# A change to a kernel

A Trainium2 kernel in raw Bass. Each change is traced through the code before it is run; then its result is given, and at the end why.

## The inputs

From the reference program:

~~~python
kernel_name = 'mk_conv_attn_hybrid_d2_conv_nhwc128_e7f0a8'
~~~

The reference program's inputs, by name, type and shape:

~~~text
x: float32 [4, 64, 64, 128]
L0_conv_w_qkv: float32 [128, 384]
L0_conv_w_out: float32 [128, 128]
L0_conv_b_out: float32 [128]
L1_attn_W_qkv: float32 [384, 128]
L1_attn_W_out: float32 [128, 128]
L1_attn_b_out: float32 [128]
L1_attn_gn_w: float32 [128]
L1_attn_gn_b: float32 [128]
L1_ffn_router_w: float32 [128, 8]
L1_ffn_router_b: float32 [8]
L1_ffn_expert_w: float32 [8, 128, 128]
L1_ffn_expert_b: float32 [8, 128]
~~~

## The kernel

This version passes the check below. Parts that the changes do not touch are left out, as marked.

~~~python
import numpy as np
import concourse.bass as bass
from concourse import mybir
from contextlib import ExitStack
F32 = mybir.dt.float32
F32R = mybir.dt.float32r
U32 = mybir.dt.uint32
I32 = mybir.dt.int32
ALU = mybir.AluOpType
ACT = mybir.ActivationFunctionType
X_AX = mybir.AxisListType.X
P = 128
B = 4
N = 64 * 64
C = 128
T = N // P
H = 4
D = C // H
CH = 512
NCH = N // CH
TPB = CH // P
# ... lines 22 to 24 left out
SCALE1 = D ** -0.5
# ... lines 26 to 31 left out
HEADS = (range(LEAD), range(LEAD, H))
PART = (slice(0, LEAD * CH), slice(LEAD * CH, H * CH))
# ... lines 34 to 55 left out
    if first:
        return [jt - LAG] if jt >= LAG else []
    if jt < LAG:
        return [jt - LAG]
    return [] if jt == LAG else [0] if jt == LAG + 1 else [1, 2] if jt == LAG + 2 else [jt - LAG]
def held_before(jt):
    return max(w for w in range(jt - 12, jt) if not aside(w % T) and slot(w % T) == slot(jt))
def adds_until(j):
    if j < 0:
        return adds_until(T + j) - ADDS
    return 2 if j in (0, 2) else 4 if j in (1, 3) else 2 * (3 + ADDED.index(j))
HALF = T // 2
HCH = NCH // 2
NDVE = EXPERTS // 2
EBUF = 3
# ... lines 71 to 77 stand in the diff
    out_v = out.rearrange("b y z c -> (b y z c)").rearrange("(b p n) -> b p n", b=B, p=P)
    ctx = ExitStack()
    with ctx:
        def sb(name, shape, dt=F32, stack=ctx):
            return stack.enter_context(nc.sbuf_tensor(name, shape, dt))
        def sem(name):
            return ctx.enter_context(nc.semaphore(name))
        def settle(engine):
            engine.sem_inc(s_settled, 1)
        X = sb("X", [P, T, C])
        XT = sb("XT", [P, N])
        Q = sb("Q", [P, N])
        K = sb("K", [P, N])
        V = sb("V", [P, T, C])
        KE = sb("KE", [P, 3 * N])
        EA = sb("EA", [P, 2, H * CH])
        RM = sb("RM", [P, H, CH])
        XN = sb("XN", [P, T, C])
# ... lines 96 to 101 stand in the diff
        DACC = RM[:, :, :].rearrange("p h n -> p (h n)")
        ZX = RM[:, :, :].rearrange("p (k t) n -> p k t n", k=2)
        WQKV = sb("WQKV", [P, 3 * C])
        WOUT0 = sb("WOUT0", [P, C])
        WR = sb("WR", [P, EXPERTS])
        RB = sb("RB", [P, EXPERTS])
        BO0 = sb("BO0", [P, C])
        BO1 = sb("BO1", [P, C])
        GNW = sb("GNW", [P, C])
        GNB = sb("GNB", [P, C])
        EB = sb("EB", [P, TPB, C])
        WEXP = sb("WEXP", [P, EXPERTS, C])
        WQKV1 = sb("WQKV1", [P, 3 * C])
        WOUT1 = sb("WOUT1", [P, C])
        CONST = sb("CONST", [P, 6 * P])
        IDENT = CONST[:, 0:P]
        GAVG = CONST[:, P:2 * P]
        ONES = CONST[:, 2 * P:3 * P]
        NEG = CONST[:, 3 * P:4 * P]
        BLOCK = CONST[:, 4 * P:5 * P]
        RANK = CONST[:, 5 * P:5 * P + EXPERTS]
        ST = sb("ST", [P, T, 6])
        MV = sb("MV", [P, 2])
# ... lines 125 to 130 left out
        SMALL = sb("SMALL", [P, 16])
        KSUM = sb("KSUM", [P, 2])
        SS = sb("SS", [P, 2, NCH])
        MXS = sb("MXS", [P, NCH])
        RT = sb("RT", [P, T])
        RU = sb("RU", [P, T])
        RA = sb("RA", [P, T])
        RY = sb("RY", [P, T])
        MEAN = sb("MEAN", [P, T])
        FLAG = sb("FLAG", [P, 2], I32)
        NIL = sb("NIL", [P, 2, 2])
        PVC = sb("PVC", [P, CH])
        REC = sb("REC", [P, CH])
        SMC = sb("SMC", [P, CH])
        Z2 = sb("Z2", [P, 2, 2 * C])
        NM = sb("NM", [P, T])
# ... lines 147 to 152 stand in the diff
        GB = sb("GB", [P, C])
        L = sb("L", [P, T, EXPERTS])
        OH = sb("OH", [P, T, EXPERTS])
        TK = sb("TK", [P, T, EXPERTS])
        GT = sb("GT", [P, T, EXPERTS])
        G32 = sb("G32", [P, T, 32])
        GTT = sb("GTT", [P, NCH, P])
        R1 = sb("R1", [P, 4, T])
        BK8 = ctx.enter_context(nc.psum_tensor("BK8", [P, 8, CH], F32))
        BK = [BK8[:, i, :] for i in range(8)]
        PV, SM = BK[6], BK[7]
        s_settled = sem("s_settled")
        s_cmean = sem("s_cmean")
        s_centred = sem("s_centred")
        s_const = sem("s_const")
# ... lines 168 to 174 left out
        s_pre = sem("s_pre")
        s_cst = sem("s_cst")
        s_gm = sem("s_gm")
        s_gn = sem("s_gn")
# ... lines 179 to 214 left out
        s_z_a = sem("s_z_a")
        s_zT = sem("s_zT")
        s_zc = sem("s_zc")
        s_k1 = sem("s_k1")
        s_k1c = sem("s_k1c")
        s_k1m = sem("s_k1m")
        s_k1x = sem("s_k1x")
        s_k1e = sem("s_k1e")
        s_v1 = sem("s_v1")
        s_v1c = sem("s_v1c")
        s_q1 = sem("s_q1")
        s_q1s = sem("s_q1s")
        s_q1e = sem("s_q1e")
        s_q1r = sem("s_q1r")
        s_q1n = sem("s_q1n")
# ... lines 230 to 239 stand in the diff
        s_route = sem("s_route")
        s_rt = sem("s_rt")
        s_rte = sem("s_rte")
        s_gate = sem("s_gate")
        s_gtT = sem("s_gtT")
        s_gtc = sem("s_gtc")
        s_ebm = sem("s_ebm")
        s_eba = sem("s_eba")
        s_ex = sem("s_ex")
        s_comb = sem("s_comb")
        s_zx = sem("s_zx")
        s_zs = sem("s_zs")
# ... lines 252 to 258 stand in the diff
        def nth_even(c):
# ... lines 260 to 266 stand in the diff
            return EA[:, jt // 4 % 2, PART[p]] if aside(jt) else E[:, slot(jt), PART[p]]
        def head_exps(jt, h):
            columns = slice(h * CH, (h + 1) * CH)
            return EA[:, jt // 4 % 2, columns] if aside(jt) else E[:, slot(jt), columns]
        def scored(tile, p):
            first = bank(tile, HEADS[p][0])
            return BK8[:, first:first + len(HEADS[p]), :]
        k_order = (*range(HCH, NCH), *range(HCH))
        q_order = (*range(1, NCH), 0)
        block = ctx.enter_context(nc.Block())
        @block.sync
        def _(sp):
            loads = [(WQKV[:, :], w_qkv0), (WOUT0[:, :], w_out0), (WR[:, :], router_w),
                     (RB[:, :], router_b.partition_broadcast(P)), (BO0[:, :], b_out0.partition_broadcast(P)),
                     (BO1[:, :], b_out1.partition_broadcast(P)), (GNW[:, :], gn_w.partition_broadcast(P)),
                     (GNB[:, :], gn_b.partition_broadcast(P)), (CONST[:, :], consts),
                     (WQKV1[:, :], w_qkvT), (WOUT1[:, :], w_outT),
# ... lines 284 to 287 left out
            for s in range(TPB):
                sp.dma_start(EB[32 * s:32 * s + EXPERTS, s, :], expert_b).then_inc(s_eb, 16)
            def load_x(b):
                for i in range(4):
                    part = slice(i * T // 4 * C, (i + 1) * T // 4 * C)
                    sp.dma_start(XN[:, :, :].rearrange("p t c -> p (t c)")[:, part], x_v[b, :, part]).then_inc(s_x_in[i], 16)
            def store(b):
                for i in range(4):
                    part = slice(i * T // 4 * C, (i + 1) * T // 4 * C)
# ... lines 297 to 308 left out
        def _(pool):
# ... lines 310 to 314 left out
            pool.wait_ge(s_eb, TPB * 16)
            for b in range(batches):
# ... lines 317 to 323 left out
                for i in range(4):
                    part = slice(i * T // 4, (i + 1) * T // 4)
# ... lines 326 to 378 left out
                for i, c in enumerate(q_order):
                    pool.wait_ge(s_q1r, b * NCH + i + 1)
                    q = QE[:, c * CH:(c + 1) * CH].rearrange("p (g d) -> p g d", d=D)
                    r = QSUM[:, c * TPB * H:(c + 1) * TPB * H].unsqueeze(2).to_broadcast([P, TPB * H, D])
                    nc.gpsimd.tensor_tensor(q, q, r, ALU.mult).then_inc(s_q1n, 1)
# ... lines 384 to 397 left out
        def _(act):
            act.sem_inc(s_pvc, 1)
            for b in range(batches):
                if b == 0:
                    act.wait_ge(s_gn, b + 1)
                    for c in range(1, NCH, 2):
                        act.wait_ge(s_xT, b * NCH + c)
                        nc.scalar.activation(XT[:, c * CH:(c + 1) * CH], BK[c], ACT.Identity,
                                             bias=SMALL[:, 13:14], scale=SMALL[:, 12:13]).then_inc(s_xn_act, 1)
                    for i, c in enumerate(pre_order):
# ... lines 408 to 410 left out
                for i, c in enumerate(pre_order):
# ... lines 412 to 419 left out
                    if c % 2:
                        nc.scalar.activation(Q[:, c * CH:(c + 1) * CH], BK[c], ACT.Copy).then_inc(s_qh, 1)
                for i, c in enumerate(pre_order):
                    act.wait_ge(s_proj, b * (3 * NCH) + 2 * NCH + i + 1)
                    nc.scalar.activation(V[:, c * TPB:(c + 1) * TPB, :].rearrange("p t c -> p (t c)"), BK[c],
                                         ACT.Copy).then_inc(s_v, 1)
                def copy_out(after):
                    act.wait_ge(s_pv, after * T + HEAD)
                    act.wait_ge(s_ot, after)
                    nc.scalar.activation(PVC[:, :], PV, ACT.Copy).then_inc(s_pvc, 1)
                def exponentials(c):
                    for s in range(STEPS):
# ... lines 432 to 434 left out
                        if s == 2 * LAG + 2 and c:
                            act.wait_ge(s_sum, b * NCH + c)
                            nc.scalar.activation(SMC[:, :], PV, ACT.Copy).then_inc(s_smc, 1)
# ... lines 438 to 451 left out
                def transposed(done, c):
                    act.wait_ge(s_zT, b * (2 * NCH) + done * NCH + c + 1)
                    nc.scalar.activation(XT[:, c * CH:(c + 1) * CH], BK[c], ACT.Copy).then_inc(s_zc, 1)
                def normed(half):
                    act.wait_ge(s_ln, b * 2 + half + 1)
                    chunks = range(half * HCH, (half + 1) * HCH)
                    for c in chunks[1::2]:
                        for t in range(c * TPB, (c + 1) * TPB):
                            last = nc.scalar.activation(Z[:, t * C:(t + 1) * C], X[:, t, :], ACT.Identity,
                                                        bias=NM[:, t:t + 1], scale=RY[:, t:t + 1])
                        last.then_inc(s_z_a, 1)
                    for c in chunks:
                        transposed(0, c)
                def keys(c):
# ... lines 466 to 472 stand in the diff
                    chunks = range(half * HCH, (half + 1) * HCH)
                    normed(half)
                    for c in chunks:
                        keys(c)
                    if half == 0:
                        for c in chunks:
                            values1(c)
                def q_exponentials(chunks):
                    for c in chunks:
# ... lines 482 to 491 stand in the diff
                    nc.scalar.activation(kh, kh, ACT.Exp, bias=SMALL[:, 8:9],
                                         accum_out=KSUM[:, half:half + 1]).then_inc(s_k1e, 1)
                q_exponentials([2])
                for i, c in enumerate(k_order):
                    act.wait_ge(s_kT, b * NCH + i + 1)
                    nc.scalar.activation(KT[:, c * CH:(c + 1) * CH], BK[1 + i % HCH], ACT.Copy).then_inc(s_kTc, 1)
                    if 3 + i < NCH:
# ... lines 499 to 505 stand in the diff
                    nc.scalar.activation(part, BK[c], ACT.Copy).then_inc(s_x1, 1)
                def ratios():
                    ratio = R1[:, 3, :]
                    act.wait_ge(s_rt, b + 1)
                    nc.scalar.activation(ratio, ratio, ACT.Exp).then_inc(s_rte, 1)
                for c in range(NCH):
                    transposed(1, c)
                following = b + 1 < batches
                if following:
                    act.wait_ge(s_gn, b + 2)
                    for i in range(NCH):
                        act.wait_ge(s_xT, (b + 1) * NCH + i + 1)
                        nc.scalar.activation(VT[:, i * CH:(i + 1) * CH], window_bank(i), ACT.Identity,
                                             bias=SMALL[:, 13:14], scale=SMALL[:, 12:13]).then_inc(s_xv, 1)
                    for i in range(NCH):
# ... lines 521 to 523 left out
                        nc.scalar.activation(K[:, i * CH:(i + 1) * CH], window_bank(NCH + i), ACT.Copy).then_inc(s_kev, 1)
# ... lines 525 to 527 left out
                for t in range(T):
# ... lines 529 to 531 left out
                    for e in range(NDVE, EXPERTS):
                        k = slice((e - NDVE) * C, (e - NDVE + 1) * C)
                        last = nc.scalar.activation(ZX[:, t // 2 % 2, t % 2, k], expert_bank(t, 1)[:, k], ACT.Copy,
                                                    scale=GT[:, t, e:e + 1])
                    last.then_inc(s_zx, 1)
                    if following and t % TPB == TPB - 1:
                        c = t // TPB
# ... lines 539 to 541 left out
        def _(dve):
            v = nc.vector
            def chain(done, before):
                n = [0]
                def link(instruction):
                    n[0] += 1
                    instruction.then_inc(done, 1)
                    dve.wait_ge(done, before + n[0])
                return link, n
# ... lines 551 to 558 left out
            def statistics(c):
                for t in range(c * TPB, (c + 1) * TPB):
                    last = v.bn_stats(ST[:, t, :], X[:, t, :])
                return last
            def deviations(mix_link, half):
                tiles = slice(half * HALF, (half + 1) * HALF)
                me, qe, mo, qo = (ST[:, tiles, i] for i in (1, 2, 4, 5))
                ra, rt, ru = RA[:, 0:HALF], RT[:, 0:HALF], RU[:, 0:HALF]
                v.tensor_tensor(ru, qe, qo, ALU.add)
                mix_link(v.tensor_tensor(ra, me, mo, ALU.subtract))
# ... lines 569 to 571 left out
                rsqrt(mix_link, RY[:, tiles], ra, HALF)
            def layernorm(mix_link, half, last):
                mix_link(last)
                tiles = slice(half * HALF, (half + 1) * HALF)
                me, qe, mo, qo = (ST[:, tiles, i] for i in (1, 2, 4, 5))
                mean, ra, rt, ru = MEAN[:, tiles], RA[:, 0:HALF], RT[:, 0:HALF], RU[:, 0:HALF]
                v.tensor_tensor(mean, me, mo, ALU.add)
                v.tensor_tensor(ru, qe, qo, ALU.add)
                mix_link(v.tensor_tensor(ra, me, mo, ALU.subtract))
# ... lines 581 to 584 left out
                rsqrt(mix_link, RY[:, tiles], ra, HALF)
                v.scalar_tensor_tensor(NM[:, tiles], mean, -1.0, RY[:, tiles], ALU.mult, ALU.mult).then_inc(s_ln, 1)
                for c in range(half * HCH, (half + 1) * HCH, 2):
                    for t in range(c * TPB, (c + 1) * TPB):
                        last = v.tensor_scalar(Z[:, t * C:(t + 1) * C], X[:, t, :], MEAN[:, t:t + 1], RY[:, t:t + 1],
                                               ALU.subtract, ALU.mult)
                    last.then_inc(s_z_d, 1)
            group_link, group_n = chain(s_group, 0)
            def group_statistics(g):
                return v.bn_stats(GST[:, g, :], XN[:, :, g * PER:(g + 1) * PER])
            def group_rows(last):
# ... lines 596 to 599 left out
                group_link(v.tensor_tensor(GD[:, :], me, mo, ALU.subtract))
# ... lines 601 to 622 left out
            for b in range(batches):
                def group_norm(nb):
                    dve.wait_ge(s_gm, nb * 3 + 2)
                    pre_link(v.tensor_scalar(RA[:, 0:1], group_bank(nb)[:, G + 1:G + 2], -1.0, 1e-5, ALU.mult, ALU.add))
                    rsqrt(pre_link, SMALL[:, 12:13], RA[:, 0:1], 1)
                    v.tensor_tensor(SMALL[:, 13:14], group_bank(nb)[:, G:G + 1], SMALL[:, 12:13],
                                    ALU.mult).then_inc(s_gn, 1)
                if b == 0:
                    pre_link, pre_n = chain(s_pre, 0)
# ... lines 632 to 637 left out
                    group_norm(0)
                    dve.wait_ge(s_gn, 1)
                    for c in pre_order[1::2]:
                        dve.wait_ge(s_xT, c or NCH)
                        v.tensor_scalar(XT[:, c * CH:(c + 1) * CH], BK[c], SMALL[:, 12:13], SMALL[:, 13:14],
                                        ALU.mult, ALU.add).then_inc(s_xn_dve, 1)
                def q_maximum(i):
                    c = pre_order[i]
                    dve.wait_ge(s_sq, b * NCH + i + 1)
                    return v.reduce_max(MXS[:, c:c + 1], SQ[:, 1, c * CH:(c + 1) * CH], X_AX)
                if b == 0:
                    for i, c in enumerate(pre_order):
# ... lines 650 to 653 left out
                for i, c in enumerate(pre_order):
# ... lines 655 to 659 left out
                pre_link(q_maximum(NCH - 1))
                v.reduce_max(RA[:, 2:3], MXS[:, :], X_AX)
                pre_link(v.reduce_sum(RA[:, 0:2], SS[:, :, :], X_AX))
                pre_link(v.tensor_scalar(RA[:, 0:3], RA[:, 0:3], 1e-24, None, ALU.max))
                rsqrt(pre_link, SMALL[:, 6:9], RA[:, 0:3], 3)
                v.tensor_tensor(SMALL[:, 9:10], SMALL[:, 6:7], SMALL[:, 7:8], ALU.mult)
                pre_link(v.tensor_tensor(SMALL[:, 10:11], SMALL[:, 7:8], SMALL[:, 8:9], ALU.mult))
                v.tensor_tensor(SMALL[:, 14:15], SMALL[:, 10:11], RA[:, 2:3], ALU.mult).then_inc(s_bound, 1)
                first, others = slice(0, CH), slice(CH, N)
                v.tensor_scalar(Q[:, first], Q[:, first], SMALL[:, 9:10], None, ALU.mult).then_inc(s_qs, 1)
                dve.wait_ge(s_gm, b * 3 + 3)
                pre_link(v.reduce_max(SMALL[0:1, 15:16], BK[0][0:1, 0:H], X_AX))
                limit = SCALE1 * safe_bound / SCALE0
                v.tensor_scalar(FLAG[0:1, 0:1], SMALL[0:1, 15:16], limit, None, ALU.is_gt)
                v.tensor_scalar(FLAG[0:1, 1:2], SMALL[0:1, 15:16], limit, 0.0, ALU.is_gt, ALU.is_equal).then_inc(s_flag, 1)
                dve.wait_ge(s_qh, b * (NCH // 2) + NCH // 2)
                v.tensor_scalar(Q[:, others], Q[:, others], SMALL[:, 9:10], None, ALU.mult).then_inc(s_qs, 1)
                dve.wait_ge(s_flag, b + 1)
                dve.wait_ge(s_bias, b * 4 + 1)
                assert pre_n[0] == PRE_LINKS, pre_n
# ... lines 680 to 703 left out
                def attend(c, safe):
# ... lines 705 to 730 left out
                    for i, jt in enumerate(ADDED):
# ... lines 732 to 768 left out
                mix_link, mix_n = chain(s_mix, b * MIX_LINKS)
                dve.wait_ge(s_bias, b * 4 + 4)
                def onto_x(ready, done, c):
                    dve.wait_ge(ready, b * NCH + c + 1)
                    part = X[:, c * TPB:(c + 1) * TPB, :].rearrange("p t c -> p (t c)")
# ... lines 774 to 788 left out
                def k_maxima(chunks):
                    for c in chunks:
                        dve.wait_ge(s_k1c, b * NCH + c + 1)
                        v.reduce_max(MXS[:, c:c + 1], K[:, c * CH:(c + 1) * CH], X_AX).then_inc(s_k1m, 1)
                def q_shifted(chunks):
                    for c in chunks:
                        g = slice(c * TPB * H, (c + 1) * TPB * H)
                        dve.wait_ge(s_q1, b * NCH + c + 1)
                        q = BK[c].rearrange("p (g d) -> p g d", d=D)
                        e = QE[:, c * CH:(c + 1) * CH].rearrange("p (g d) -> p g d", d=D)
                        mix_link(v.reduce_max(QM[:, g], q, X_AX))
                        v.tensor_tensor(e, q, QM[:, g].unsqueeze(2).to_broadcast([P, TPB * H, D]),
                                        ALU.subtract).then_inc(s_q1s, 1)
                def q_summed(places):
                    for c in q_order[places]:
                        g = slice(c * TPB * H, (c + 1) * TPB * H)
                        dve.wait_ge(s_q1e, b * NCH + c + 1)
                        mix_link(v.reduce_sum(QSUM[:, g], QE[:, c * CH:(c + 1) * CH].rearrange("p (g d) -> p g d", d=D), X_AX))
                        v.reciprocal(QSUM[:, g], QSUM[:, g]).then_inc(s_q1r, 1)
                k_maxima(range(HCH))
                q_shifted(range(HCH // 2))
                k_maxima(range(HCH, NCH))
# ... lines 811 to 855 stand in the diff
                        last = statistics(c)
                    mix_link(last)
                half_statistics(0)
                deviations(mix_link, 0)
                for c in range(HCH, NCH):
                    onto_x(s_y2, s_x1, c)
                def over(x2):
                    return x2.unsqueeze(2).to_broadcast([P, T, EXPERTS])
                rank = RANK.unsqueeze(1).to_broadcast([P, T, EXPERTS])
                first, other, top, ratio = (R1[:, i, :] for i in range(4))
                def logits(half):
                    tiles = slice(half * HALF, (half + 1) * HALF)
                    bank = BK[7 * half][:, 0:HALF * EXPERTS].rearrange("p (t e) -> p t e", e=EXPERTS)
                    dve.wait_ge(s_route, b * 2 + half + 1)
                    return v.tensor_tensor(L[:, tiles, :], bank,
                                           RY[:, tiles].unsqueeze(2).to_broadcast([P, HALF, EXPERTS]), ALU.mult)
                def one_hot(best, onehot):
                    mix_link(v.reduce_max(best, L[:, :, :], X_AX))
                    mix_link(v.tensor_tensor(onehot, L[:, :, :], over(best), ALU.is_equal))
                    mix_link(v.tensor_tensor(onehot, onehot, rank, ALU.mult))
                    mix_link(v.reduce_max(top, onehot, X_AX))
                    mix_link(v.tensor_tensor(onehot, rank, over(top), ALU.is_equal))
                def best_two():
# ... lines 879 to 883 left out
                    v.tensor_tensor(ratio, other, first, ALU.subtract).then_inc(s_rt, 1)
# ... lines 885 to 898 left out
                def combine(c):
                    part = X[:, c * TPB:(c + 1) * TPB, :].rearrange("p t c -> p (t c)")
# ... lines 901 to 903 left out
                    for t in range(c * TPB, (c + 1) * TPB):
# ... lines 905 to 922 left out
                assert mix_n[0] == MIX_LINKS, mix_n
        @block.tensor
        def _(pe):
            def mm(o, lhsT, rhs, start=True, stop=True, shared=False):
                return nc.tensor.matmul(o, lhsT, rhs, start=start, stop=stop, skip_group_check=shared)
            def transposes(dst, src, c):
                for t in range(c * TPB, (c + 1) * TPB):
                    last = nc.tensor.transpose(dst[:, (t % TPB) * P:(t % TPB + 1) * P], src(t), IDENT)
                return last
            def group_means(nb):
                pe.wait_ge(s_cst, nb * 2 + 1)
                mm(group_bank(nb)[:, 0:G], NEG, GM[:, :]).then_inc(s_gm, 1)
            def group_moments(nb):
                pe.wait_ge(s_cst, nb * 2 + 2)
                mm(group_bank(nb)[:, G:G + 1], GM4[:, :, :].rearrange("p g e -> p (g e)"), NEG[:, 0:1])
                mm(group_bank(nb)[:, G + 1:G + 2], GV4[:, :, :].rearrange("p g e -> p (g e)"), NEG[:, 0:1]).then_inc(s_gm, 1)
            pe.sem_inc(s_pv, HEAD)
            pe.wait_ge(s_const, 12 * 16)
            pe.wait_ge(s_eb, TPB * 16)
            for i in range(2):
                mm(BK[i], NEG, WEXP[:, i * NDVE:(i + 1) * NDVE, :].rearrange("p e c -> p (e c)"))
            mm(BK[2][:, 0:EXPERTS], NEG, WR[:, :]).then_inc(s_cmean, 1)
            pe.wait_ge(s_centred, 1)
            for b in range(batches):
# ... lines 947 to 950 left out
                if b == 0:
                    for c in pre_order:
                        if c == 1 or c and c % 2 == 0:
                            pe.wait_ge(s_x_in[c // 2], 16)
                        if c == 0:
                            group_means(0)
                            group_moments(0)
                            pe.wait_ge(s_gn, 1)
                        transposes(BK[c], lambda t: XN[:, t, :], c).then_inc(s_xT, 1)
                xt = VT if b else XT
                def projected(c, m):
                    mm(BK[c], WQKV[:, m * C:(m + 1) * C], xt[:, c * CH:(c + 1) * CH]).then_inc(s_proj, 1)
# ... lines 963 to 969 left out
                for i, c in enumerate(pre_order):
# ... lines 971 to 973 left out
                for i, c in enumerate(pre_order):
# ... lines 975 to 978 left out
                    if i == NCH - 2:
                        pe.wait_ge(s_bound, b + 1)
                        pe.wait_ge(s_copied, b * (NCH + NCH // 2) + NCH + NCH // 2)
                        mm(BK[0][0:1, 0:H], SMALL[:, 14:15], BLOCK[:, 0:P:D]).then_inc(s_gm, 1)
                    if c == 0:
                        pe.wait_ge(s_flag, b + 1)
                    for t in range(c * TPB, (c + 1) * TPB):
                        last = mm(BK[c][:, (t % TPB) * C:(t % TPB + 1) * C], xt[:, t * P:(t + 1) * P], WQKV[:, 2 * C:3 * C])
                    last.then_inc(s_proj, 1)
                def scores(tile, p, safe):
                    c, jt = tile // T, tile % T
                    for h in HEADS[p]:
                        rows = slice(D * h, D * h + D)
                        last = mm(BK[bank(tile, h)], K[rows, jt * P:(jt + 1) * P], Q[rows, c * CH:(c + 1) * CH], stop=safe)
                    if not safe:
                        for h in HEADS[p]:
                            last = mm(BK[bank(tile, h)], NEG, RM[:, h, :], start=False)
                    last.then_inc(s_scores, 1)
                def maxima(c):
                    for s in range(STEPS):
                        jt, p = s // 2, s % 2
                        pe.wait_ge(s_gmax, b * GEN + c * STEPS + (s + 1))
                        for h in HEADS[p]:
                            rows = slice(D * h, D * h + D)
                            last = mm(BK[bank(0, h)], K[rows, jt * P:(jt + 1) * P], Q[rows, c * CH:(c + 1) * CH])
                        last.then_inc(s_gscore, 1)
                    pe.wait_ge(s_gred, b * (NCH + 1) + c + 1)
                def values(jt):
                    for h in range(H):
                        last = mm(PV[D * h:D * h + D, :], V[:, jt, D * h:D * h + D], head_exps(jt, h),
                                  start=(jt == 0), stop=(jt == T - 1))
                    last.then_inc(s_pv, 1)
                def sums(after, par):
                    pe.wait_ge(s_merge, after * 2 + MERGE0)
                    pe.wait_ge(s_rec, after)
                    for h in range(H):
                        a = ACC[:, par, h * CH:(h + 1) * CH]
                        last = mm(PV[D * h:D * h + D, :], ONES[:, 0:D], a)
                    last.then_inc(s_sum, 1)
                def last_sums():
# ... lines 1019 to 1022 left out
                    for h in range(H):
                        mm(SM[D * h:D * h + D, :], ONES[:, 0:D], ACC[:, 1, h * CH:(h + 1) * CH], stop=False)
                    for h in range(H):
                        last = mm(SM[D * h:D * h + D, :], ONES[:, 0:D], DACC[:, h * CH:(h + 1) * CH], start=False)
# ... lines 1027 to 1057 left out
                def project(c):
                    for t in range(c * TPB, (c + 1) * TPB):
                        last = mm(BK[c][:, (t % TPB) * C:(t % TPB + 1) * C], Q[:, t * P:(t + 1) * P], WOUT0[:, :])
# ... lines 1061 to 1081 left out
                def residual(c):
                    part = X[:, c * TPB:(c + 1) * TPB, :].rearrange("p t c -> p (t c)")
                    mm(BK[c], IDENT, part, stop=False, shared=True)
                def transposed(c):
                    if c % 2:
                        pe.wait_ge(s_z_a, b * (NCH // 2) + c // 2 + 1)
                    else:
                        pe.wait_ge(s_z_d, b * (NCH // 2) + c // 2 + 1)
                    transposes(BK[c], lambda t: Z[:, t * C:(t + 1) * C], c).then_inc(s_zT, 1)
                def token_major(c, weights, signal):
                    for t in range(c * TPB, (c + 1) * TPB):
                        last = mm(BK[c][:, (t % TPB) * C:(t % TPB + 1) * C], XT[:, t * P:(t + 1) * P], weights)
                    last.then_inc(signal, 1)
                for half in range(2):
                    chunks = range(half * HCH, (half + 1) * HCH)
                    for c in chunks:
                        transposed(c)
                    for c in chunks:
                        pe.wait_ge(s_zc, b * (2 * NCH) + c + 1)
                        mm(BK[c], WQKV1[:, C:2 * C], XT[:, c * CH:(c + 1) * CH]).then_inc(s_k1, 1)
# ... lines 1102 to 1125 stand in the diff
                    if i < HCH:
                        pe.wait_ge(s_q1s, b * NCH + i + 2)
                    else:
                        pe.wait_ge(s_kTc, b * NCH + i - HCH + 1)
                    transposes(BK[1 + i % HCH], lambda t: K[:, t * P:(t + 1) * P], c).then_inc(s_kT, 1)
# ... lines 1131 to 1168 stand in the diff
                    last.then_inc(s_y2, 1)
                def turned(c):
                    pe.wait_ge(s_x1, b * NCH + c + 1)
                    transposes(BK[c], lambda t: X[:, t, :], c).then_inc(s_zT, 1)
                def route(c):
                    half = c // HCH
                    for t in range(c * TPB, (c + 1) * TPB):
                        i = t % HALF
                        last = mm(BK[7 * half][:, i * EXPERTS:(i + 1) * EXPERTS], XT[:, t * P:(t + 1) * P], WR[:, :])
                    if c % HCH == HCH - 1:
                        last.then_inc(s_route, 1)
                def expert(t, part):
                    return mm(expert_bank(t, part), XT[:, t * P:(t + 1) * P],
                              WEXP[:, part * NDVE:(part + 1) * NDVE, :].rearrange("p e c -> p (e c)"))
                for c in range(HCH):
                    second(c)
                for c in range(HCH):
                    turned(c)
                second(HCH)
                second(HCH + 1)
# ... lines 1189 to 1194 stand in the diff
                route(3)
                def first_experts():
                    for t in range(EBUF):
                        expert(t, 0)
                        expert(t, 1).then_inc(s_ex, 1)
                for c in range(HCH, NCH):
                    turned(c)
                pe.wait_ge(s_zc, b * (2 * NCH) + 2 * NCH)
                for c in range(HCH, NCH):
                    route(c)
                if following:
                    for i in range(NCH):
                        if i >= 6:
                            pe.wait_ge(s_xv, b * NCH + i - 5)
                        transposes(window_bank(i), lambda t: XN[:, t, :], i).then_inc(s_xT, 1)
                    for i in range(NCH):
# ... lines 1211 to 1213 left out
                        mm(window_bank(NCH + i), WQKV[:, C:2 * C], VT[:, i * CH:(i + 1) * CH]).then_inc(s_proj, 1)
                    pe.wait_ge(s_kev, b * NCH + NCH)
                first_experts()
                def gates(half):
                    pe.wait_ge(s_gate, b + 1)
                    for k in range(HCH):
                        a = HCH * half + k
                        last = nc.tensor.transpose(BK[7 * half][:, k * P:(k + 1) * P],
                                                   G32[:, TPB * a:TPB * (a + 1), :].rearrange("p t e -> p (t e)"), IDENT)
                    last.then_inc(s_gtT, 1)
                def biases(c):
# ... lines 1225 to 1228 left out
                    mm(BK[7 * (c // HCH)], GTT[:, c, :], EB[:, :, :].rearrange("p t c -> p (t c)")).then_inc(s_ebm, 1)
# ... lines 1230 to 1232 left out
                for t in range(EBUF, T):
                    if t % TPB == 0:
                        biases(t // TPB)
# ... lines 1236 to 1241 left out
def constants():
# ... lines 1243 to 1246 left out
    return np.concatenate([
        np.eye(P), (i[:, None] // per == i[None, :] // per) / per, np.ones((P, P)), np.full((P, P), -1.0 / P),
        (i[:, None] // D == i[None, :] // D) * SCALE1, rank], axis=1).astype(np.float32)
# ... lines 1250 to 1265 left out
~~~

## The check

Each version is built for the chip and then run in the instruction-level simulator with its race detector on. The run must end, and the outputs must be finite and agree with the reference within bounds. A version can fail by a data race, a semaphore race, a deadlock, NaN or inf, wrong values, a read of memory that it has not written, or a refusal by the build. The simulator fills memory that was never written with NaN and refuses most reads of bytes that still belong to an earlier tile.

## Change 1, to the kernel above

~~~diff
--- before.py
+++ after.py
@@ -71,7 +71,7 @@
 PRE_LINKS = 28
 GROUPS = (3, 4, 5, 6)
 PER = C // G
-MIX_LINKS = 115
+MIX_LINKS = 117
 def hybrid_kernel(nc, x, w_qkv0, w_out0, b_out0, w_qkvT, w_outT, b_out1, gn_w, gn_b, router_w, router_b,
                   expert_w, expert_b, consts, out, safe_bound=SAFE_BOUND, batches=B):
     x_v = x.rearrange("b y z c -> (b y z c)").rearrange("(b p n) -> b p n", b=B, p=P)
@@ -96,6 +96,7 @@
         E = KE[:, :].rearrange("p (r n) -> p r n", r=RING)
         SQ = KE[:, 0:2 * N].rearrange("p (m n) -> p m n", m=2)
         KT, QE, Z = KE[:, 0:N], KE[:, N:2 * N], KE[:, 2 * N:3 * N]
+        GS, MQ, MA, ATC, WV = (KE[:, 2 * N + i * C:2 * N + (i + 1) * C] for i in range(5))
         QT = EA[:, :, :].rearrange("p k n -> p (k n)")
         VT = V[:, :, :].rearrange("p t c -> p (t c)")
         ACC = XT[:, :].rearrange("p (g n) -> p g n", g=2)
@@ -147,6 +148,7 @@
         QM = sb("QM", [P, T * H])
         QSUM = sb("QSUM", [P, T * H])
         CTX = sb("CTX", [P, C])
+        KZ = sb("KZ", [P, C])
         AT = sb("AT", [P, C])
         AT2 = sb("AT2", [P, C])
         GA = sb("GA", [P, C])
@@ -230,10 +232,11 @@
         s_kT = sem("s_kT")
         s_kTc = sem("s_kTc")
         s_ctx = sem("s_ctx")
+        s_kz = sem("s_kz")
         s_at = sem("s_at")
         s_qT = sem("s_qT")
         s_qTc = sem("s_qTc")
-        s_y1 = sem("s_y1")
+        s_gram = sem("s_gram")
         s_y2 = sem("s_y2")
         s_bst = sem("s_bst")
         s_gst = sem("s_gst")
@@ -252,7 +255,7 @@
         COMB = T * NDVE
         PAIRS = T // 2 * 3
         def group_bank(b):
-            return BK[7] if b else BK[0]
+            return BK[6] if b else BK[0]
         def window_bank(i):
             return BK[1 + i % 6]
         pre_order = (*range(1, NCH), 0)
@@ -260,7 +263,9 @@
             return c // 2 if c else NCH // 2
         def nth_odd(c):
             return (c + 1) // 2
-        OPENED = 3
+        TURNS = 5
+        def turn_bank(i):
+            return BK[1 + i % TURNS]
         def expert_bank(t, part):
             return BK[1 + 2 * (t % EBUF) + part]
         def exps(jt, p):
@@ -466,7 +471,7 @@
                     act.wait_ge(s_k1, b * NCH + c + 1)
                     nc.scalar.activation(K[:, c * CH:(c + 1) * CH], BK[c], ACT.Copy).then_inc(s_k1c, 1)
                 def values1(c):
-                    act.wait_ge(s_v1, b * NCH + c + 1)
+                    act.wait_ge(s_v1, b * HCH + c + 1)
                     nc.scalar.activation(V[:, c * TPB:(c + 1) * TPB, :].rearrange("p t c -> p (t c)"), BK[c],
                                          ACT.Copy).then_inc(s_v1c, 1)
                 for half in range(2):
@@ -482,10 +487,7 @@
                         act.wait_ge(s_q1s, b * NCH + c + 1)
                         nc.scalar.activation(QE[:, c * CH:(c + 1) * CH], QE[:, c * CH:(c + 1) * CH],
                                              ACT.Exp).then_inc(s_q1e, 1)
-                for c in range(HCH, NCH):
-                    values1(c)
-                    if c < HCH + 2:
-                        q_exponentials([c - HCH])
+                q_exponentials([0, 1])
                 act.wait_ge(s_k1x, b + 1)
                 for half in (1, 0):
                     kh = K[:, half * HALF * P:(half + 1) * HALF * P]
@@ -499,7 +501,7 @@
                         q_exponentials([3 + i])
                 for i, c in enumerate(q_order):
                     act.wait_ge(s_qT, b * NCH + i + 1)
-                    nc.scalar.activation(QT[:, c * CH:(c + 1) * CH], BK[c], ACT.Copy).then_inc(s_qTc, 1)
+                    nc.scalar.activation(QT[:, c * CH:(c + 1) * CH], turn_bank(i), ACT.Copy).then_inc(s_qTc, 1)
                 for c in range(HCH):
                     act.wait_ge(s_y2, b * NCH + c + 1)
                     part = X[:, c * TPB:(c + 1) * TPB, :].rearrange("p t c -> p (t c)")
@@ -811,45 +813,52 @@
                 dve.wait_ge(s_k1m, b * NCH + NCH)
                 mix_link(v.reduce_max(SMALL[:, 10:11], MXS[:, :], X_AX))
                 v.tensor_scalar(SMALL[:, 8:9], SMALL[:, 10:11], -1.0, None, ALU.mult).then_inc(s_k1x, 1)
-                q_shifted(range(HCH // 2, HCH))
+                q_shifted(range(HCH // 2, HCH + 1))
                 q_summed(slice(0, 1))
-                q_shifted(range(HCH, NCH))
+                q_shifted(range(HCH + 1, NCH))
                 q_summed(slice(1, HCH))
+                dve.wait_ge(s_ctx, b * 3 + 1)
+                v.tensor_copy(KZ[:, :], BK[0][:, 0:C]).then_inc(s_kz, 1)
                 dve.wait_ge(s_k1e, b * 2 + 2)
                 mix_link(v.tensor_tensor(SMALL[:, 9:10], KSUM[:, 0:1], KSUM[:, 1:2], ALU.add))
                 mix_link(v.reciprocal(SMALL[:, 11:12], SMALL[:, 9:10]))
-                dve.wait_ge(s_ctx, b * 2 + 1)
-                v.scalar_tensor_tensor(CTX[:, :], BK[0][:, 0:C], SMALL[:, 11:12], BLOCK,
+                dve.wait_ge(s_ctx, b * 3 + 2)
+                v.scalar_tensor_tensor(CTX[:, :], BK[5][:, 0:C], SMALL[:, 11:12], BLOCK,
                                        ALU.mult, ALU.mult).then_inc(s_at, 1)
+                q_summed(slice(HCH, NCH))
                 following = b + 1 < batches
                 if following:
                     group_spread(b + 1)
-                q_summed(slice(HCH, NCH))
-                dve.wait_ge(s_ctx, b * 2 + 2)
+                dve.wait_ge(s_ctx, b * 3 + 3)
                 v.scalar_tensor_tensor(AT[:, :], BO1[:, :], 1.0 / H, BK[0][:, C:2 * C],
                                        ALU.mult, ALU.add).then_inc(s_at, 1)
-                if following:
-                    pre_link, pre_n = chain(s_pre, (b + 1) * PRE_LINKS)
-                    group_norm(b + 1)
                 mix_link(v.memset(G32[:, :, :], 0.0))
-                for i, c in enumerate(q_order):
-                    dve.wait_ge(s_y1, b * NCH + i + 1)
-                    last = v.bn_stats(ST[:, c, :], BK[c])
-                mix_link(last)
+                dve.wait_ge(s_gram, b + 1)
+                mix_link(v.tensor_copy(GS, BK[7][:, 0:C]))
+                mix_link(v.reduce_sum(SMALL[:, 1:2], GS, X_AX))
+                v.tensor_scalar(MQ, BLOCK, SMALL[:, 1:2], 1.0 / (SCALE1 * H * N), ALU.mult, ALU.mult)
+                v.tensor_scalar(MA, ONES, SMALL[:, 1:2], 1.0 / (H * N), ALU.mult, ALU.mult).then_inc(s_bst, 1)
+                dve.wait_ge(s_gst, b * 3 + 1)
+                v.tensor_tensor(ATC, AT[:, :], BK[0][:, 2 * C:3 * C], ALU.subtract).then_inc(s_bst, 1)
+                mix_link(v.bn_stats(ST[:, 0, :], BK[0][:, 3 * C:4 * C]))
                 settle(dve)
-                v.bn_aggr(MV[:, :], ST[:, 0:NCH, :].rearrange("p a s -> p (a s)")).then_inc(s_bst, 1)
-                dve.wait_ge(s_gst, b * 2 + 1)
-                mix_link(v.tensor_copy(SMALL[:, 0:1], BK[7][:, 0:1]))
-                mix_link(v.tensor_tensor(SMALL[:, 1:2], MV[:, 0:1], SMALL[:, 0:1], ALU.add))
-                v.scalar_tensor_tensor(SMALL[:, 2:3], SMALL[:, 1:2], SMALL[:, 1:2], MV[:, 1:2],
-                                       ALU.mult, ALU.add).then_inc(s_bst, 1)
-                dve.wait_ge(s_gst, b * 2 + 2)
-                mix_link(v.tensor_scalar(RA[:, 0:1], BK[7][:, 1:2], -1.0, 1e-5, ALU.mult, ALU.add))
+                v.bn_aggr(MV[:, :], ST[:, 0, :]).then_inc(s_bst, 1)
+                dve.wait_ge(s_bst, b * 4 + 3)
+                v.tensor_scalar(SMALL[:, 0:1], MV[:, 0:1], -1.0, None, ALU.mult)
+                dve.wait_ge(s_gst, b * 3 + 2)
+                mix_link(v.tensor_tensor(WV, ATC, BK[7][:, C:2 * C], ALU.mult))
+                v.reduce_sum(SMALL[:, 2:3], WV, X_AX).then_inc(s_bst, 1)
+                dve.wait_ge(s_gst, b * 3 + 3)
+                mix_link(v.tensor_scalar(RA[:, 0:1], BK[7][:, 0:1], -1.0 / N, 1e-5, ALU.mult, ALU.add))
+                mix_link(v.tensor_tensor(RA[:, 0:1], RA[:, 0:1], MV[:, 1:2], ALU.add))
                 rsqrt(mix_link, SMALL[:, 3:4], RA[:, 0:1], 1)
                 mix_link(v.tensor_scalar(GA[:, :], GNW[:, :], SMALL[:, 3:4], None, ALU.mult))
                 v.scalar_tensor_tensor(GB[:, :], GA[:, :], SMALL[:, 0:1], GNB[:, :], ALU.mult, ALU.add)
                 mix_link(v.tensor_tensor(AT2[:, :], AT[:, :], GA[:, :], ALU.mult))
                 v.scalar_tensor_tensor(AT2[:, :], GB[:, :], 1.0 / H, AT2[:, :], ALU.mult, ALU.add).then_inc(s_at, 1)
+                if following:
+                    pre_link, pre_n = chain(s_pre, (b + 1) * PRE_LINKS)
+                    group_norm(b + 1)
                 def half_statistics(half):
                     for c in range(half * HCH, (half + 1) * HCH):
                         dve.wait_ge(s_x1, b * NCH + c + 1)
@@ -1102,24 +1111,30 @@
                     if half == 0:
                         pe.wait_ge(s_ot, b * NCH + NCH + 1)
                         project(7)
-                    for c in chunks:
-                        pe.wait_ge(s_k1c, b * NCH + c + 1)
-                        token_major(c, WQKV1[:, 2 * C:3 * C], s_v1)
                     if half == 0:
                         for c in chunks:
-                            pe.wait_ge(s_v1c, b * NCH + c + 1)
+                            pe.wait_ge(s_k1c, b * NCH + c + 1)
+                            token_major(c, WQKV1[:, 2 * C:3 * C], s_v1)
+                        for c in chunks:
+                            pe.wait_ge(s_v1c, b * HCH + c + 1)
                             token_major(c, WQKV1[:, 0:C], s_q1)
                 for c in range(HCH, NCH):
-                    pe.wait_ge(s_v1c, b * NCH + c + 1)
+                    pe.wait_ge(s_k1c, b * NCH + c + 1)
                     token_major(c, WQKV1[:, 0:C], s_q1)
                 following = b + 1 < batches
                 def context(i):
                     pe.wait_ge(s_kTc, b * NCH + i + 1)
                     c = k_order[i]
+                    if i == HCH:
+                        pe.wait_ge(s_q1s, b * NCH + 6)
                     for t in range(c * TPB, (c + 1) * TPB):
-                        last = mm(BK[0][:, 0:C], KT[:, t * P:(t + 1) * P], V[:, t, :],
-                                  start=(t == k_order[0] * TPB), stop=(t == (k_order[-1] + 1) * TPB - 1))
-                    return last
+                        k = KT[:, t * P:(t + 1) * P]
+                        if c >= HCH:
+                            last = mm(BK[0][:, 0:C], Z[:, t * C:(t + 1) * C], k, start=(t == HALF), stop=(t == T - 1))
+                        else:
+                            last = mm(BK[5][:, 0:C], k, V[:, t, :], start=(t == 0), stop=False)
+                    if i == HCH - 1:
+                        last.then_inc(s_ctx, 1)
                 for i, c in enumerate(k_order):
                     if i % HCH == 0:
                         pe.wait_ge(s_k1e, b * 2 + i // HCH + 1)
@@ -1131,38 +1146,56 @@
                     if i >= HCH - 1:
                         context(i - HCH + 1)
                 for i in range(HCH + 1, NCH):
-                    last = context(i)
-                last.then_inc(s_ctx, 1)
+                    context(i)
+                pe.wait_ge(s_kz, b + 1)
+                mm(BK[5][:, 0:C], KZ[:, :], WQKV1[:, 2 * C:3 * C], start=False).then_inc(s_ctx, 1)
                 if following:
                     pe.wait_ge(s_q1s, b * NCH + NCH)
                     group_means(b + 1)
-                for i, c in enumerate(q_order):
+                def gram(i):
+                    pe.wait_ge(s_q1n, b * NCH + i + 1)
+                    c = q_order[i]
+                    for t in range(c * TPB, (c + 1) * TPB):
+                        last = mm(BK[7][:, 0:C], QE[:, t * P:(t + 1) * P], QE[:, t * P:(t + 1) * P],
+                                  start=(t == q_order[0] * TPB), stop=(t == (q_order[-1] + 1) * TPB - 1))
+                    return last
+                def turn(i):
+                    if i >= TURNS:
+                        pe.wait_ge(s_qTc, b * NCH + i - TURNS + 1)
+                    transposes(turn_bank(i), lambda t: QE[:, t * P:(t + 1) * P], q_order[i]).then_inc(s_qT, 1)
+                pe.wait_ge(s_q1s, b * NCH + NCH)
+                for i in range(NCH):
                     if i == 4:
                         pe.wait_ge(s_at, b * 3 + 1)
                         mm(BK[0][:, C:2 * C], CTX[:, :], WOUT1[:, :]).then_inc(s_ctx, 1)
-                        if following:
-                            group_moments(b + 1)
-                    if c == 0:
-                        pe.wait_ge(s_at, b * 3 + 2)
-                    pe.wait_ge(s_q1n, b * NCH + i + 1)
-                    if c == 7 and following:
-                        pe.wait_ge(s_gn, b + 2)
-                    transposes(BK[c], lambda t: QE[:, t * P:(t + 1) * P], c).then_inc(s_qT, 1)
-                for i, c in enumerate(q_order):
-                    pe.wait_ge(s_qTc, b * NCH + i + 1)
-                    for t in range(c * TPB, (c + 1) * TPB):
-                        last = mm(BK[c][:, (t % TPB) * C:(t % TPB + 1) * C], QT[:, t * P:(t + 1) * P], AT[:, :])
-                    last.then_inc(s_y1, 1)
-                pe.wait_ge(s_bst, b * 2 + 1)
-                mm(BK[7][:, 0:1], NEG, MV[:, 0:1]).then_inc(s_gst, 1)
-                pe.wait_ge(s_bst, b * 2 + 2)
-                mm(BK[7][:, 1:2], NEG, SMALL[:, 2:3]).then_inc(s_gst, 1)
-                for c in range(OPENED):
+                    last = gram(i)
+                    if i == NCH - 1:
+                        last.then_inc(s_gram, 1)
+                turn(0)
+                turn(1)
+                if following:
+                    group_moments(b + 1)
+                pe.wait_ge(s_at, b * 3 + 2)
+                pe.wait_ge(s_bst, b * 4 + 1)
+                mm(BK[0][:, 2 * C:3 * C], MQ, AT[:, :])
+                mm(BK[0][:, 3 * C:4 * C], MA, AT[:, :]).then_inc(s_gst, 1)
+                turn(2)
+                turn(3)
+                pe.wait_ge(s_bst, b * 4 + 2)
+                mm(BK[7][:, C:2 * C], GS, ATC).then_inc(s_gst, 1)
+                turn(4)
+                turn(5)
+                pe.wait_ge(s_bst, b * 4 + 4)
+                mm(BK[7][:, 0:1], NEG, SMALL[:, 2:3]).then_inc(s_gst, 1)
+                turn(6)
+                turn(7)
+                pe.wait_ge(s_bst, b * 4 + 3)
+                residual(0)
+                for c in range(1, HCH):
+                    pe.wait_ge(s_qTc, b * NCH + min(c + TURNS, NCH))
                     residual(c)
                 pe.wait_ge(s_at, b * 3 + 3)
                 def second(c):
-                    if OPENED <= c < HCH:
-                        residual(c)
                     for t in range(c * TPB, (c + 1) * TPB):
                         last = mm(BK[c][:, (t % TPB) * C:(t % TPB + 1) * C], QT[:, t * P:(t + 1) * P], AT2[:, :],
                                   start=(c >= HCH), shared=(c < HCH))
@@ -1189,6 +1222,8 @@
                 pe.wait_ge(s_zc, b * (2 * NCH) + NCH + HCH)
                 route(0)
                 route(1)
+                if following:
+                    pe.wait_ge(s_gn, b + 2)
                 second(HCH + 2)
                 route(2)
                 second(HCH + 3)
~~~

### Trace

1. Hunks in order.
- `MIX_LINKS` 115 to 117.
- `GS, MQ, MA, ATC, WV` alias KE columns 2N to 2N+640, inside Z.
- New SBUF `KZ` (512 bytes per partition).
- `s_kz` is new; `s_gram` replaces `s_y1`.
- `group_bank` for b>0 moves from BK[7] to BK[6].
- `turn_bank` is BK[1..5]; `OPENED` goes.
- ACT: `values1` only for half 0, `s_v1` counted by HCH; QT copies read `turn_bank(i)`.
- DVE: KZ copy, CTX from BK[5], Gram statistics, later `group_norm`.
- PE: no V for the upper half, split context, `gram`, `turn`, reordered residuals.
- PE: `s_gn` wait before `second(HCH + 2)`.

2. Link count. The old statistics block had memset, last, copy to SMALL 0, sum to SMALL 1, and RA: 5. The new one has memset, GS copy, reduce_sum, bn_stats, WV, RA, RA: 7. `q_shifted` and `q_summed` cover the same chunks in total, and the CTX pair stays. 115 + 2 = 117 agrees.

3. Space. KZ adds 512 bytes. EXPERTS and several buffers are in left-out lines, so the total cannot be formed.

4. Value chunks. `values1` runs for c=0..3 and increments `s_v1c` four times per batch; PE waits `b * HCH + c + 1`: 1..4 for b=0, 5..8 for b=1. For c=4..7 PE now waits `s_k1c` c+1 and writes BK[c]. Was BK[c] free? The awaited ACT copy into K is its last reader. Upper V is no longer read in this layer: `context` uses V only for c<4.

5. Context mathematics. For c=4..7, `mm(BK[0][:, 0:C], Z[...], k)` gives the sum of Z_t^T k_t. After the KZ copy, `mm(BK[5], KZ, Wv, start=False)` adds (Z^T k)^T Wv = k^T Z Wv, which is k^T V. Z upper starts at 2N+2048, beyond 2N+640, so the new aliases miss it. PE already waited `s_z_a`/`s_z_d` for those chunks. The alias bytes are lower-half Z, last read by the half 0 transposes, long before `s_gram`.

6. Context accumulation. k_order is 4,5,6,7,0,1,2,3. BK[0] starts at t=16=HALF and stops at 31; BK[5] starts at t=0 and gets the final product with start off. Does anything else start in BK[5] between? K transposes use BK[1..4]; `turn(4)` comes later. BK[5]'s q chunk is released by `s_q1s` 6, waited at i==4. BK[0]'s q chunk is released by `s_q1s` 2 at the first transpose. Both groups stand.

7. Deadlock on this stretch?
- DVE runs q_shifted 2,3,4; PE transpose i=3 needs `s_q1s` 5, met.
- q_summed of chunk 1 needs `s_q1e` 2, met by `q_exponentials([0, 1])`.
- q_shifted 5,6,7 then lets ACT exponentiate 5, 6 and 7 inside its KT loop.
- q_summed 2,3,4 needs `s_q1e` 5, given at ACT i=1.
- DVE waits `s_ctx` 1, given by context(3) at PE i=6, which needs `s_kTc` 4; ACT's copy i=3 needs only steps already released.
- `s_kz` then frees the last product, and `s_ctx` 2 frees CTX.

No cycle.

8. Gram loop. PE waits `s_q1s` 8, so BK[6] and BK[7] are drained. At i=4 it waits `s_at` 1, which DVE gives before `q_summed(slice(HCH, NCH))`; no circle with `s_q1n` 5. Start is t=4 (chunk 1), stop is t=3 (chunk 0, last). Nothing else touches BK[7] meanwhile. WOUT1's product goes to BK[0], whose KZ reader finished before `s_kz`. The count of `s_ctx` is 3 per batch, matching 3b+1..3.

9. group_spread now follows the second q_summed. PE issues group_means before gram and group_moments after turn(1); the means need no later DVE work in the printed lines. group_spread's body is left out. On the printed order DVE can finish it before it waits `s_ctx` 3, already issued at i=4. No cycle shows.

10. Statistics. G = Q^T Q. Each q row sums to H, so row sums of G over H*N give mean q. MA^T AT puts each column mean on all partitions; bn_stats over 128 columns gives the global mean and the variance of column means. BLOCK holds SCALE1, so dividing by SCALE1*H*N makes MQ a per-head mean; subtracting it centres AT because each head's q sums to 1. `mm(GS, ATC)` is G ATC as G is symmetric. Summing ATC * G ATC, through NEG (-1/128), times -1/N, is the within-column variance; MV[1] adds the rest. SMALL 0 = -mean, as GB expects. The algebra is right, and centring avoids subtracting large squares.

11. Order of that chain. `s_bst` per batch: MA 1, ATC 2, bn_aggr 3, reduce_sum 4, all DVE. Is MQ covered by MA's increment? MQ is earlier on the strictly FIFO DVE queue, and the Trainium skill states that a next DVE op starts only when the pipe has drained; MA reads nothing of MQ. SMALL 1 and GS are linked before use. AT is followed by the linked memset before ATC reads it. ATC is followed by linked bn_stats before WV. SMALL 0 is followed by linked WV before GB.

12. Banks in the chain.
- BK[0] columns 2C.. are written after `s_at` 2, DVE's last earlier read.
- residual(0) overwrites BK[0] after `s_bst` 3, which follows ATC and bn_stats.
- BK[7] C:2C is written after `s_bst` 2, which follows the GS read.
- BK[7] column 0 is written after `s_bst` 4, which follows WV's read.
- second(7) comes after `s_at` 3.

The Trainium skill says two engines on one bank and quadrant collide; each pair here has a wait. Operands: WV and ATC each take one PSUM input, which is legal.

13. Turns. i=0..4 use BK[1..5]; i=5,6,7 reuse BK[1..3] after `s_qTc` 1,2,3. ACT reads the same `turn_bank(i)`. BK[5] is rewritten only after `s_at` 1, hence after the CTX read. residual(1) waits 6 (turns 0 and 5), residual(2) 7, residual(3) 8: each last reader is done, and the 8 covers all QT before `second`. second(c) for c<4 accumulates with start off on the residual.

14. group_norm in BK[6]. DVE reads it after `s_at` 3; the next PE writer of bank 6 is second(6). `pe.wait_ge(s_gn, b + 2)` precedes it. Can that wait stall? DVE needs only `s_gm`, issued earlier. Earlier PE work uses BK[0..5]. `pre_link` is rebound just before the call. In the last batch no group read exists, so skipping the wait is harmless.

15. Next batch over the aliases. KE is refilled after PE's reads of GS, MQ, MA and ATC, which precede the s_gst-driven `s_at` 3 and thus `s_y2`, on which ACT waits. KZ is rewritten only after a later `s_ctx`. Ordered.

16. Weighing. No fault is found. The riskiest new access is PE's BK[5] accumulation shared between the q chunk, context and turn(4), closed by `pe.wait_ge(s_q1s, b * NCH + 6)` and `pe.wait_ge(s_at, b * 3 + 1)`. Left over are the left-out body of group_spread and the space total. The forecast is a pass.

Verdict before the run: it passes the check (chance of passing: 83 in 100).

### Result

The version passed the check.

## Why change 1 passed

A near version failed with a data race:

~~~text
PsumBankConflict: PSUM bank conflict (core 0): Activation READ(BK8) and the earlier PE WRITE(BK8) both use PSUM bank 3, partitions 0-31, and nothing orders them: the earlier instruction is PE instruction #2429 and engine Activation is only synchronized with PE instructions through #2428.
Prior Instruction I-42784 :  PE Matmult wait:S[s_qTc]>=3 out=[dt.float32@BK8_set+1536:[[4096, 128], [1, 512]]] in=[dt.float32@X_set+1536:[[4096, 128], [1, 512]], dt.float32@CONST_set:[[768, 128], [1, 128]]] start_tensor_calc=True stop_tensor_calc=False tile_size=(128, 128) tile_position=(0, 0) 
[cut]
~~~

From that version to this one (the hunks that bear on the fault; 6 others are left out):

~~~diff
--- before.py
+++ after.py
@@ -1190,12 +1190,9 @@
                 turn(6)
                 turn(7)
-                pe.wait_ge(s_qTc, b * NCH + 3)
-                residual(3)
-                pe.wait_ge(s_qTc, b * NCH + 7)
-                residual(1)
-                pe.wait_ge(s_qTc, b * NCH + NCH)
-                residual(2)
                 pe.wait_ge(s_bst, b * 4 + 3)
                 residual(0)
+                for c in range(1, HCH):
+                    pe.wait_ge(s_qTc, b * NCH + min(c + TURNS, NCH))
+                    residual(c)
                 pe.wait_ge(s_at, b * 3 + 3)
                 def second(c):
~~~

The easiest place to break is the reuse of BK[1..5] by `turn` and then by `residual`. `turn_bank(i)` is `BK[1 + i % TURNS]` with five banks, so BK[3] holds turn 2 and later turn 7, each copied out by ACT with an increment of `s_qTc`. `residual(3)` may write BK[3] only after the eighth copy. This version waits `b * NCH + min(c + TURNS, NCH)`: 6, 7 and 8 for c = 1, 2, 3, the last reader of each bank.

The near version ran `residual(3)` straight after `turn(7)` behind `pe.wait_ge(s_qTc, b * NCH + 3)`, which of the two turns in BK[3] covers only turn 2. The message shows that Matmult: wait `S[s_qTc]>=3`, output `BK8_set+1536` (bank 3), input `X_set+1536` (chunk 3). ACT was synchronized only through PE #2428, likely the end of `turn(7)`, while the write is #2429. The unordered read is likely ACT's copy of turn 7; the message does not give its columns. The near waits for `residual(1)` (7) and `residual(2)` (8) were sufficient, against 6 and 7 needed.

The deciding rule is in the message: two engines on one bank and partitions need an order. The Trainium skill's PSUM page says the same per bank and quadrant.

The trace in hindsight. The forecast was right. Step 13 decided it: turns 5, 6 and 7 reuse BK[1..3], and the waits 6, 7 and 8 reach the last copies. Step 16 ranked BK[5] riskiest, while the near version broke in BK[3].

Step 14 is false in "Earlier PE work uses BK[0..5]": `mm(BK[7][:, C:2 * C], GS, ATC)` and the `SMALL` product use BK[7]; no PE work between `group_moments(b + 1)` and `second(6)` writes bank 6. Step 11 is false in "starts only when the pipe has drained": the VectorE page adds that a next op not held starts earlier, and that the DRAIN is no visibility fence.

Step 9 is false in "follows the second q_summed": `group_spread(b + 1)` now follows the third call, `q_summed(slice(HCH, NCH))`; before the change it followed the second.

Steps 3 and 9 rested on left-out lines. The pass settles the space and `group_spread` doubts for the simulator; a chip was not run.

To carry over. When transposes rotate through fewer PSUM banks than there are turns, find for each later writer the last turn that used its bank, and check that its wait counts that turn's copy-out rather than the first one's.
